# A change to a kernel

A Trainium2 kernel in raw Bass. Each change is traced through the code before it is run; then its result is given, and at the end why.

## The inputs

From the reference program:

~~~python
kernel_name = 'mk_gnn_ffn_d2_gnn_r8_e70db1'
~~~

The reference program's inputs, by name, type and shape:

~~~text
x: float32 [6250, 256]
src: int32 [206250]
dst: int32 [206250]
edge_type_500: int32 [206250]
L0_gnn_W1: float32 [256, 256]
L0_gnn_W2: float32 [256, 256]
L0_gnn_b: float32 [256]
L0_ffn_weight: float32 [256, 256]
L0_ffn_bias: float32 [256]
L1_gnn_relation_emb: float32 [500, 256]
L1_gnn_msg_w: float32 [4, 64, 64]
L1_gnn_msg_b: float32 [4, 64]
L1_gnn_upd_w: float32 [4, 64, 64]
L1_gnn_upd_b: float32 [4, 64]
L1_gnn_gate_w: float32 [1, 256]
L1_gnn_gate_b: float32 [1]
L1_ffn_attention_mask: float32 [8, 1, 1, 512]
L1_ffn_wr: float32 [256, 1]
L1_ffn_br: float32 [1]
L1_ffn_w1: float32 [256, 1024]
L1_ffn_b1: float32 [1024]
L1_ffn_w2: float32 [1024, 256]
L1_ffn_b2: float32 [256]
~~~

## The kernel

This version passes the check below. Parts that the changes do not touch are left out, as marked.

~~~python
import concourse.bass as bass
from concourse import mybir
from contextlib import ExitStack
from math import ceil, sqrt
F32 = mybir.dt.float32
BF16 = mybir.dt.bfloat16
F16 = mybir.dt.float16
I32 = mybir.dt.int32
ALU = mybir.AluOpType
ACT = mybir.ActivationFunctionType
AX = mybir.AxisListType.X
P = 128
N = 6250
D = 256
E = 206250
R = 500
H = 1024
NB = -(-N // P)
TAIL = N - (NB - 1) * P
W = 260
DW = D + 1
C = 35
WIN = C * P
SLOTS = NB * C
GRAN = 15
NP = 125
PER = E // NP
GROUPS = PER // GRAN
RG = 18
BURST = [6, 3]
MM = 6
MMS = -(-SLOTS // MM)
SG = 7
SPB = C // SG
BIN = 63
RB = 3
RANKS = -(-NB // RB)
BANKS = 4
RK = 4
RP = R // RK
BINS = -(-R // BIN)
PAIRS = BINS - 1
PT = 2 * BIN
TO_BIN = -(-(1 << 16) // BIN)
HT = H // P
HG = 30
HN = PER // HG
TC = -(-SLOTS // P)
TOP = N // 2 - 1
FFNS = -(-NB // 2)
LAST = 5 * (NB - 1)
OUT_OF_REACH = 1 << 13
DIGITS = 10
TRIALS = 7
COUNTS = DIGITS + 3
EPS = 1e-5
UT = E // NP
SK = 3
U = 7
def turns(b):
    n = (P if b < NB - 1 else TAIL) * E / N
    out = []
    for j in range(1, BINS):
        f = j * BIN / R
        spread = 4 * sqrt(n * f * (1 - f) + n * f * f)
        out.append((max(int((n * f - spread) // P), 0), min(ceil((n * f + spread) / P), C)))
    return out
def pairs(b, k):
    first = [0] + [lo for lo, hi in turns(b)]
    end = [hi for lo, hi in turns(b)] + [C]
    has = [c for c in range(BINS) if first[c] <= k < end[c]]
    odd = len(has) % 2 and has[-1] == PAIRS
    return list(range(has[0] - odd, has[-1] + 1, 2))
def visits(n):
    b, g = n // SPB, n % SPB
    out, at = [], 0
    for c in range(PAIRS):
        i = 0
        while i < SG:
            many = 0
            while i + many < SG and c in pairs(b, SG * g + i + many):
                many += 1
            if many:
                out.append((c, i, many, at))
                at += many
            i += many + 1
    return out
ROOM = max(at + many for n in range(NB * SPB) for c, first, many, at in visits(n))
class Chain:
    def __init__(self, eng, sem):
        self.eng, self.sem, self.n = eng, sem, 0
    def __call__(self, ins):
        self.n += 1
        ins.then_inc(self.sem, 1)
        self.eng.wait_ge(self.sem, self.n)
def program(nc, x, src, dst, etype, w1_0, w2_0, b_0, wf, bf, rel, msg_w, msg_b, upd_w, upd_b,
            gate_w, gate_b, wr, br, w1, b1, w2, b2, out):
    ctx = ExitStack()
    with ctx:
        def sb(name, shape, dt=F32):
            return ctx.enter_context(nc.sbuf_tensor(name, shape, dt))
        def sem(name):
            return ctx.enter_context(nc.semaphore(name))
        t1_d = nc.dram_tensor("t1_d", (NB * P, W), F32).ap()
        t2_d = nc.dram_tensor("t2_d", (NB * P, W), F32).ap()
        types_d = nc.dram_tensor("types_d", (RANKS * RB * C, P), F16).ap()
        relw_d = nc.dram_tensor("relw_d", (R, DW), F32).ap()
        acc_d = nc.dram_tensor("acc_d", (NB * P, W), F32).ap()
        X = sb("X", [P, NB, D])
        accf = sb("accf", [P, NB * W])
        work = sb("work", [P, 11404])
        srci = sb("srci", [P, SLOTS], I32)
        dstf = sb("dstf", [P, SLOTS])
        both = sb("both", [P, 12 * D])
        typ = sb("typ", [P, SLOTS + 1], F16)
        sel = both[:, 0:3 * SG * P].rearrange("p (h j e) -> p h j e", h=3, e=P)
        acc = accf[:, :].rearrange("p (b w) -> p b w", w=W)
        gath = work[:, 0:RG * W].rearrange("p (k w) -> p k w", w=W)
        o = RG * W
        types_w = work[:, o:o + SG * P].bitcast(F16).rearrange("p (h n) -> p h n", h=2)
        types = types_w[:, :, :].rearrange("p h (i e) -> p h i e", e=P)
        o += SG * P
        oht = work[:, o:o + ROOM * P].bitcast(BF16).rearrange("p (h v e) -> p h v e", h=2, e=P)
        RW = RB * C
        o = RG * W
        marked = work[:, o:o + BINS * RW // 2].bitcast(BF16).rearrange("p (b c k) -> p b c k", b=RB, c=BINS)
        o += BINS * RW // 2
        before = work[:, o:o + BINS * C].rearrange("p (c k) -> p c k", c=BINS)
        o += BINS * C
        good = work[:, o:o + RW]
        quarter = work[:, o + RW:o + 2 * RW]
        src_a = work[:, o + 2 * RW:o + 3 * RW].bitcast(I32)
        src_b = work[:, o + 3 * RW:o + 4 * RW].bitcast(I32)
        spot = work[:, o + 4 * RW:o + 5 * RW]
        o += 5 * RW
        spot_q = work[:, o:o + 2 * RW].rearrange("p (r w) -> p r w", r=2)
        o += 2 * RW
        spot_s = work[:, o:o + 2 * RW].rearrange("p (r w) -> p r w", r=2)
        o += 2 * RW
        load3 = work[:, o:o + 6 * RW].rearrange("p (r j w) -> p r j w", r=2, j=3)
        o += 6 * RW
        to_q = work[:, o:o + SG * P].bitcast(F16).rearrange("p (h i q) -> p h i q", h=2, q=P)
        o += SG * P
        to_s = work[:, o:o + SG * C].bitcast(BF16).rearrange("p (h i s) -> p h i s", h=2, s=C)
        o += SG * C
        to_s3 = work[:, o:o + 3 * SG * C].bitcast(F16).rearrange("p (h i j s) -> p h i j s", h=2, i=SG, j=3)
        o += 3 * SG * C
        sorted3 = work[:, o:o + (NB * 3 * C + 1) // 2].bitcast(F16)[:, 0:NB * 3 * C].rearrange("p (b j k) -> p b j k", j=3, k=C)
        assert o + (NB * 3 * C + 1) // 2 <= 11404
        o = 0
        feat = accf[:, o:o + 2 * D]
        o += 2 * D
        feat_t = accf[:, o:o + 2 * D]
        o += 2 * D
        xhat = accf[:, o:o + D]
        o += D
        embed = accf[:, o:o + 2 * D].rearrange("p (r d) -> p r d", r=2)
        o += 2 * D
        ffn = accf[:, o:o + D]
        o += D
        ffn_t = accf[:, o:o + D]
        o += D
        row = accf[:, o:o + 2 * W].rearrange("p (r w) -> p r w", r=2)
        o += 2 * W
        typf = accf[:, o:o + SLOTS]
        o += SLOTS
        word = accf[:, o:o + RW].bitcast(I32)
        o += RW
        types_h = accf[:, o:o + P].bitcast(F16).rearrange("p (r e) -> p r e", r=2)
        o += P
        turn_at = accf[:, o:o + PAIRS * NB].rearrange("p (b c) -> p b c", c=PAIRS)
        o += PAIRS * NB
        early = accf[:, o:o + PAIRS * NB].rearrange("p (b c) -> p b c", c=PAIRS)
        old = both[:, 3 * SG * P:3 * SG * P + W]
        zero = work[:, 11404 - W:11404]
        u_rows, u_rel, u_old = gath[0:NP, 0, :], gath[0:NP, 1, :], gath[0:NP, 2, :]
        u_edge = gath[0:NP, 3, :].bitcast(I32)[:, P:P + 3]
        u_dst = gath[0:NP, 3, :].bitcast(I32)[:, 0:NP]
        u_dstf, u_own = gath[0:NP, 4, 0:NP], gath[0:NP, 4, P:P + 1]
        src_n = work[0:NP, 0:PER].bitcast(I32)
        o = PER
        dst_n = work[0:NP, o:o + PER + 1].bitcast(I32)
        o += PER + 2
        hhi = work[0:NP, o:o + PER // 2].bitcast(BF16)
        o += PER // 2
        hlo = work[0:NP, o:o + PER // 2].bitcast(BF16)
        o += PER // 2
        ohlo = work[0:NP, o:o + HG * P].bitcast(BF16).rearrange("p (r l t) -> p r l t", r=2, l=P)
        o += HG * P
        ohhi = work[0:NP, o:o + HG * NB].bitcast(BF16).rearrange("p (r l t) -> p r l t", r=2, l=NB)
        lo_i = accf[0:NP, 0:PER].bitcast(I32)
        hi_i = accf[0:NP, PER:2 * PER].bitcast(I32)
        o = 2 * PER
        counted = accf[0:NP, o:o + HG * P // 2].bitcast(BF16).rearrange("p (l t) -> p l t", l=P)
        o += HG * P // 2
        wraw = accf[:, o:o + 3 * 2 * D].rearrange("p (m t i) -> p m t i", m=3, t=2)
        o += 3 * 2 * D
        cmp1 = accf[0:NP, o:o + (NB + 1) * GROUPS].rearrange("p (b g) -> p b g", g=GROUPS)
        typi = accf[:, o:o + SLOTS].bitcast(I32)
        descent = dstf[0:NP, 0:PER]
        rel_sb = sel[:, :, :, :].rearrange("p h j e -> p (h j e)")[:, 0:RK * DW].rearrange("p (k w) -> p k w", w=DW)
        dsti = dstf[:, :].bitcast(I32)
        o = RG * W + SG * P + ROOM * P
        f1 = work[:, o:o + 2 * H].rearrange("p (t n) -> p t n", t=2)
        o += 2 * H
        f2 = work[:, o:o + HT * D].rearrange("p (t n) -> p t n", t=HT)
        o += HT * D
        assert o + 320 <= 11404
        idle = [accf[:, NB * W - 320:NB * W].bitcast(BF16), work[:, o:o + 320].bitcast(BF16)]
        late = typ[:, :].bitcast(F32)
        sums = late[:, 0:DW]
        turned = late[:, DW + 1:DW + 1 + D]
        hat = late[:, DW + 1 + D:DW + 1 + 2 * D]
        fed_out = accf[:, 0:NB * D].rearrange("p (b d) -> p b d", d=D)
        relb = sb("relb", [P, 3, PAIRS, DW + 1], BF16)
        tid = sb("tid", [P, PAIRS])
        gw = sb("gw", [P, DW + 1])
        spare = both[:, 6 * D:12 * D].rearrange("p (r d) -> p r d", r=6)
        gprod = both[:, 10 * D:12 * D].rearrange("p (r d) -> p r d", r=2)
        gb = sb("gb", [P, 1])
        glog = sb("glog", [P, RK])
        ident = sb("ident", [P, P])
        ones = sb("ones", [P, P])
        iof = sb("iof", [P, P])
        iob = sb("iob", [P, P], BF16)
        w1s = sb("w1s", [P, 2, D])
        w2s = sb("w2s", [P, 2, D])
        wt = sb("wt", [P, 3, 2, D])
        b0s = sb("b0s", [P, D])
        bfs = sb("bfs", [P, D])
        mbs = sb("mbs", [P, D])
        ubs = sb("ubs", [P, D])
        st = sb("st", [P, 6])
        mean = sb("mean", [P, NB])
        rstd = sb("rstd", [P, NB])
        sm0 = sb("sm0", [P, NB])
        less = sb("less", [P, NB])
        sm1 = sb("sm1", [P, NB])
        rdeg = sb("rdeg", [P, NB])
        degu = sb("degu", [P, NB])
        has = sb("has", [P, NB])
        inq = sb("inq", [P, NB])
        mv = sb("mv", [P, 4])
        ssq = sb("ssq", [P, NB])
        b128 = sb("b128", [P, NB])
        ends = sb("ends", [P, GROUPS])
        cnt = sb("cnt", [P, NB + 2])
        starts = sb("starts", [P, NB + 1])
        gaps = sb("gaps", [P, NB])
        bad = sb("bad", [P, 1])
        start_i = sb("start_i", [P, NB], I32)
        unsorted = sb("unsorted", [P, 2], I32)
        hid = [w1s[:, 0, :], w1s[:, 1, :], w2s[:, 0, :], w2s[:, 1, :], wt[:, 0, 0, :], wt[:, 0, 1, :], b0s[:, :], bfs[:, :]]
        sqj = sb("sqj", [P, D])
        mixed = sqj[:, :]
        trib = sqj[:, 0:P // 2].bitcast(BF16)
        oneb = sqj[:, P // 2:P].bitcast(BF16)
        wrc = sb("wrc", [P, 2])
        brs = sb("brs", [P, 1])
        b1s = sb("b1s", [P, HT])
        b2s = sb("b2s", [P, D])
        tri = sb("tri", [P, P])
        valid = sb("valid", [P, NB])
        score = sb("score", [P, NB])
        keyed = sb("keyed", [P, NB])
        flag = sb("flag", [P, NB])
        tie = sb("tie", [P, NB])
        pick = sb("pick", [P, NB])
        shift = sb("shift", [P, DIGITS], I32)
        digit = sb("digit", [P, TRIALS], I32)
        digits = ends[:, 0:DIGITS * TRIALS].bitcast(I32).rearrange("p (i t) -> p i t", t=TRIALS)
        unit = sb("unit", [P, DIGITS])
        found = sb("found", [P, 1])
        trial = sb("trial", [P, TRIALS], I32)
        gain = sb("gain", [P, 1])
        gain_i = sb("gain_i", [P, 1], I32)
        reach = gprod[:, :, :].rearrange("p r d -> p (r d)")[:, 0:TRIALS * NB].rearrange("p (t b) -> p t b", b=NB)
        hits = sb("hits", [P, TRIALS])
        sign = sb("sign", [P, 1])
        want = sb("want", [P, 1])
        thr = sb("thr", [P, 1])
        need = sb("need", [P, 1])
        psE = ctx.enter_context(nc.psum_tensor("psE", [P, 4, 512], F32))
        psT = ctx.enter_context(nc.psum_tensor("psT", [P, 2, 512], F32))
        psY = ctx.enter_context(nc.psum_tensor("psY", [P, 2, 512], F32))
        psR = [psT[:, 0, :], psT[:, 1, :], psY[:, 0, :], psY[:, 1, :]]
        psA, psB = psE[:, 2, :], psE[:, 3, :]
        s_const = sem("s_const")
        s_pool = sem("s_pool")
        s_dve = sem("s_dve")
        s_pad = sem("s_pad")
        s_x = sem("s_x")
        s_src = sem("s_src")
        s_dst = sem("s_dst")
        s_w = sem("s_w")
        s_gw = sem("s_gw")
        s_oh = sem("s_oh")
        s_hl = sem("s_hl")
        s_hmm = sem("s_hmm")
        s_hist = sem("s_hist")
        s_cnt = sem("s_cnt")
        s_lo = sem("s_lo")
        s_tp = sem("s_tp")
        s_win = sem("s_win")
        s_esrc = sem("s_esrc")
        s_edst = sem("s_edst")
        s_etyp = sem("s_etyp")
        s_kneg = sem("s_kneg")
        s_wt = sem("s_wt")
        s_wc = sem("s_wc")
        s_sq = sem("s_sq")
        s_sqd = sem("s_sqd")
        s_typd = [sem(f"s_typd{k}") for k in range(2)]
        s_oht = sem("s_oht")
        s_rel = sem("s_rel")
        s_pause = sem("s_pause")
        s_rk = sem("s_rk")
        s_rp = sem("s_rp")
        s_pl = sem("s_pl")
        s_pair = sem("s_pair")
        s_split = sem("s_split")
        s_t1 = sem("s_t1")
        s_tq = sem("s_tq")
        s_t3 = sem("s_t3")
        s_sm = sem("s_sm")
        s_so = sem("s_so")
        s_idx = sem("s_idx")
        s_zero = sem("s_zero")
        s_zerod = sem("s_zerod")
        s_old = sem("s_old")
        s_feat = sem("s_feat")
        s_feat_tp = sem("s_feat_tp")
        s_feat_t = sem("s_feat_t")
        s_msg = sem("s_msg")
        s_embed = sem("s_embed")
        s_norm = sem("s_norm")
        s_var1 = sem("s_var1")
        s_std1 = sem("s_std1")
        s_ffn = sem("s_ffn")
        s_ffn_tp = sem("s_ffn_tp")
        s_ffn_t = sem("s_ffn_t")
        s_fed = sem("s_fed")
        s_var2 = sem("s_var2")
        s_std2 = sem("s_std2")
        s_row = sem("s_row")
        s_rowd = [sem(f"s_rowd{k}") for k in range(2)]
        s_typf = sem("s_typf")
        s_typ_tp = sem("s_typ_tp")
        s_typ_h = sem("s_typ_h")
        s_trow = sem("s_trow")
        s_arow = sem("s_arow")
        s_mean = sem("s_mean")
        s_scaled = sem("s_scaled")
        s_td = sem("s_td")
        s_sel = sem("s_sel")
        s_mm = sem("s_mm")
        s_ev = sem("s_ev")
        s_po = sem("s_po")
        s_sums_tp = sem("s_sums_tp")
        s_sums_t = sem("s_sums_t")
        s_bias = sem("s_bias")
        s_mix = sem("s_mix")
        s_upd = sem("s_upd")
        s_upd_tp = sem("s_upd_tp")
        s_upd_t = sem("s_upd_t")
        s_new = sem("s_new")
        s_var3 = sem("s_var3")
        s_std3 = sem("s_std3")
        s_hn = sem("s_hn")
        s_hn_tp = sem("s_hn_tp")
        s_hn_t = sem("s_hn_t")
        s_sc = sem("s_sc")
        s_score = sem("s_score")
        s_f1 = sem("s_f1")
        s_hid = sem("s_hid")
        s_f2 = sem("s_f2")
        s_y = sem("s_y")
        s_fw = sem("s_fw")
        s_hits = sem("s_hits")
        s_total = sem("s_total")
        s_done = sem("s_done")
        s_out = sem("s_out")
        s_relw = sem("s_relw")
        s_relwd = sem("s_relwd")
        s_turn = sem("s_turn")
        s_uzero = sem("s_uzero")
        s_uacc = sem("s_uacc")
        s_uto = sem("s_uto")
        s_uown = sem("s_uown")
        s_utile = sem("s_utile")
        s_usel = sem("s_usel")
        s_uprod = sem("s_uprod")
        s_umm = sem("s_umm")
        s_uadd = sem("s_uadd")
        s_tb = [sem(f"s_tb{h}") for h in range(2)]
        s_g = [sem(f"s_g{k}") for k in range(RG)]
        s_uload = [sem(f"s_uload{k}") for k in range(SK)]
        s_urows = [sem(f"s_urows{k}") for k in range(SK)]
        s_uold = [sem(f"s_uold{k}") for k in range(SK)]
        s_uput = [sem(f"s_uput{k}") for k in range(SK)]
        block = ctx.enter_context(nc.Block())
        def loads(layer, n):
            r = n % RG
            return layer * -(-(SLOTS - r) // RG) + n // RG + 1
        def summed(n):
            return n // SLOTS * MMS + -(-(n % SLOTS) // MM)
        def due(n, j):
            b = (n - j) // SPB
            return [b] if n >= j and (n - j) % SPB == 0 and b < NB else []
        def due3(n, j):
            return [r for r in range(RANKS) if n == SPB * (RB * r + blocks_of(r)) + j]
        def due2(n, j):
            return [(n - j) // (2 * SPB)] if n >= j and (n - j) % (2 * SPB) == 0 and (n - j) // (2 * SPB) < FFNS else []
        def pair_of(m):
            return range(2 * m, min(2 * m + 2, NB))
        def blocks_of(r):
            return min(RB, NB - RB * r)
        @block.sync
        def _(sp):
            firsts = [sp.alloc_register(f"first{k}") for k in range(U)]
            sp.wait_ge(s_pad, 1)
            sp.dma_start(src_n, src.rearrange("(p e) -> p e", e=PER)).then_inc(s_src, 16)
            sp.dma_start(dst_n[:, 0:PER], dst.rearrange("(p e) -> p e", e=PER)).then_inc(s_dst, 16)
            sp.dma_start(dst_n[0:NP - 1, PER:PER + 1], dst.rearrange("(p e) -> p e", e=PER)[1:NP, 0:1],
                         allow_slow_non_contiguous=True).then_inc(s_dst, 16)
            sp.dma_start(rel_sb[0:RP, :, 0:D], rel.rearrange("(k p) d -> p k d", k=RK)).then_inc(s_gw, 16)
            sp.dma_start(gw[:, 0:D], gate_w.broadcast_to([P, D])).then_inc(s_gw, 16)
            sp.dma_start(gb[:, :], gate_b.rearrange("(o d) -> o d", o=1).broadcast_to([P, 1])).then_inc(s_gw, 16)
            sp.dma_start(X[:, 0:NB - 1, :], x[0:(NB - 1) * P, :].rearrange("(b p) d -> p b d", p=P)).then_inc(s_x, 16)
            sp.dma_start(X[0:TAIL, NB - 1, :], x[(NB - 1) * P:N, :]).then_inc(s_x, 16)
            sp.wait_ge(s_tp, 1)
            for c in range(NB // U):
                sp.load(firsts, start_i[0:1, U * c:U * c + U])
                for k in range(U):
                    b = U * c + k
                    first = sp.snap(firsts[k], min_val=0, max_val=E - WIN)
                    for a, t, done in ((dst, dsti, s_edst), (src, srci, s_esrc), (etype, typi, s_etyp)):
                        sp.dma_start(t[:, C * b:C * b + C],
                                     a[bass.ds(first, WIN)].rearrange("(p k) -> p k", k=C)).then_inc(done, 16)
            def table():
                for c in range(NB // 7):
                    sp.wait_ge(s_trow, 4 * (c + 1))
                    sp.wait_ge(s_arow, 3 * (c + 1))
                    sp.dma_start(t1_d.rearrange("(b p) w -> p b w", p=P)[:, 7 * c:7 * c + 7, :],
                                 acc[:, 7 * c:7 * c + 7, :]).then_inc(s_td, 16)
            def load_old(layer, b):
                if b >= 1:
                    sp.wait_ge(s_mm, summed(layer * SLOTS + C * (b - 1) + MM))
                sp.dma_start(old[:, :], acc_d[P * b:P * b + P, :]).then_inc(s_old, 16)
            def store_row(b):
                sp.wait_ge(s_row, b + 1)
                sp.dma_start(t2_d[P * b:P * b + P, :], row[:, b % 2, :]).then_inc(s_rowd[b % 2], 16)
            def load_pair(c):
                q = min(PT, R - BIN * c)
                if c == 0:
                    sp.wait_ge(s_relwd, 16)
                else:
                    sp.wait_ge(s_split, c)
                sp.dma_start(gw[0:q, 0:DW], relw_d[BIN * c:BIN * c + q, :]).then_inc(s_pair, 16)
            def store_types(r):
                w = C * blocks_of(r)
                sp.wait_ge(s_typ_h, r + 1)
                sp.dma_start(types_d[RB * C * r:RB * C * r + w, :], types_h[0:w, r % 2, :]).then_inc(s_typd[r % 2], 16)
            def load_types(n):
                if n >= 2:
                    sp.wait_ge(s_oht, n - 1)
                sp.dma_start(types_w[0:PT, n % 2, :], types_d[SG * n:SG * n + SG, :].rearrange(
                    "(o s) e -> o (s e)", o=1).broadcast_to([PT, SG * P])).then_inc(s_tb[n % 2], 16)
            def unordered(layer):
                sp.load(any_drop, unsorted[0:1, layer:layer + 1])
                with sp.If_ne(any_drop, 0):
                    if layer == 1:
                        sp.wait_ge(s_uzero, 1)
                        sp.dma_start(acc_d.rearrange("(b p) w -> p b w", p=P),
                                     old[:, :].unsqueeze(1).broadcast_to([P, NB, W])).then_inc(s_uacc, 16)
                        sp.wait_ge(s_uacc, 16)
                    with sp.Fori(0, UT // SK) as i:
                        for k in range(SK):
                            e0 = (SK * i + k) * NP
                            for n, a in enumerate((src, dst, etype)):
                                sp.dma_start(u_edge[:, n:n + 1], a[bass.ds(e0, NP)].rearrange("(e o) -> e o", o=1),
                                             allow_slow_non_contiguous=True).then_inc(s_uload[k], 16)
                            sp.dma_start(u_dst, dst[bass.ds(e0, NP)].rearrange("(o e) -> o e", o=1).broadcast_to(
                                [NP, NP])).then_inc(s_uload[k], 16)
                            sp.wait_ge(s_uput[k], 16 * (layer * (UT // SK) + i) + 16)
                            sp.sem_inc(s_utile, 1)
            any_drop = sp.alloc_register("any_drop_sp")
            table()
            sp.wait_ge(s_relw, 1)
            sp.dma_start(relw_d.rearrange("(k p) d -> p k d", k=RK), rel_sb[0:RP, :, :]).then_inc(s_relwd, 16)
            sp.wait_ge(s_zerod, 16)
            unordered(0)
            sp.wait_ge(s_td, 16 * (NB // 7))
            load_old(0, 0)
            for b in range(NB + 2):
                if b % 4 == 3 and b // 4 < PAIRS:
                    load_pair(b // 4)
                if b + 1 < NB:
                    load_old(0, b + 1)
                if RB <= b < NB and b % RB == 0:
                    store_types(b // RB - 1)
                if b >= 2:
                    store_row(b - 2)
            store_types(RANKS - 1)
            sp.wait_ge(s_typd[0], 16 * -(-RANKS // 2))
            sp.wait_ge(s_typd[1], 16 * (RANKS // 2))
            sp.wait_ge(s_idx, 1)
            unordered(1)
            sp.dma_start(f1, w1.rearrange("(t p) n -> p t n", p=P)).then_inc(s_fw, 16)
            sp.dma_start(f2, w2.rearrange("(t p) n -> p t n", p=P)).then_inc(s_fw, 16)
            load_old(1, 0)
            load_types(0)
            load_types(1)
            for n in range(2, NB * SPB):
                if n % SPB == SPB - 1 and n // SPB + 1 < NB:
                    load_old(1, n // SPB + 1)
                load_types(n)
            for c in range(NB // 7):
                b0, full = 7 * c, min(7 * c + 7, NB - 1)
                sp.wait_ge(s_done, b0 + 7)
                sp.dma_start(out[b0 * P:full * P, :].rearrange("(b p) d -> p b d", p=P), X[:, b0:full, :]).then_inc(s_out, 16)
            sp.dma_start(out[(NB - 1) * P:N, :], X[0:TAIL, NB - 1, :]).then_inc(s_out, 16)
            sp.wait_ge(s_out, 16 * (NB // 7 + 1))
        @block.gpsimd
        def _(pool):
            pool.memset(ident[:, :], 0.0).then_inc(s_pool, 1)
            pool.memset(ones[:, :], 1.0).then_inc(s_const, 1)
            pool.iota(iof[:, :], [[1, P]], base=0, channel_multiplier=0, allow_small_or_imprecise_dtypes=True).then_inc(s_const, 1)
            pool.iota(iob[:, :], [[1, P]], base=0, channel_multiplier=0, allow_small_or_imprecise_dtypes=True).then_inc(s_const, 1)
            pool.iota(counted, [[1, P], [0, HG]], base=0, channel_multiplier=0, allow_small_or_imprecise_dtypes=True).then_inc(s_const, 1)
            pool.memset(tri[:, :], 1.0).then_inc(s_pool, 1)
            pool.iota(valid[:, :], [[P, NB]], base=0, channel_multiplier=1, allow_small_or_imprecise_dtypes=True).then_inc(s_const, 1)
            pool.iota(shift[:, :], [[-3, DIGITS]], base=3 * (DIGITS - 1), channel_multiplier=0).then_inc(s_const, 1)
            pool.iota(digit[:, :], [[1, TRIALS]], base=1, channel_multiplier=0).then_inc(s_const, 1)
            pool.iota(tid[:, :], [[BIN, PAIRS]], base=0, channel_multiplier=1, allow_small_or_imprecise_dtypes=True).then_inc(s_const, 1)
            pool.wait_ge(s_pool, 2)
            pool.affine_select(out=tri[:, :], in_=tri[:, :], compare_op=ALU.is_gt, fill=0.0, base=0,
                               pattern=[[1, P]], channel_multiplier=-1).then_inc(s_const, 1)
            pool.affine_select(out=ident[:, :], in_=ident[:, :], compare_op=ALU.not_equal, fill=1.0, base=0,
                               pattern=[[-1, P]], channel_multiplier=1).then_inc(s_const, 1)
            def gathers(layer, table):
                for n in range(SLOTS):
                    if n > 0 and n % BURST[layer] == 0:
                        pause = layer * (SLOTS // BURST[0]) + n // BURST[layer]
                        if pause > 1:
                            pool.wait_ge(s_pause, pause - 1)
                        pool.memset(idle[layer], 0.0).then_inc(s_pause, 1)
                    if n >= RG:
                        pool.wait_ge(s_mm, summed(layer * SLOTS + n - RG + 1))
                    pool.indirect_dma_start(gath[:, n % RG, :], None, table, bass.IndirectOffsetOnAxis(
                        ap=srci[:, n:n + 1], axis=0)).then_inc(s_g[n % RG], 16)
            any_drop = pool.alloc_register("any_drop_pool")
            def unordered(layer, table):
                pool.load(any_drop, unsorted[0:1, layer:layer + 1])
                with pool.If_ne(any_drop, 0):
                    with pool.Fori(0, UT // SK) as i:
                        for k in range(SK):
                            n = layer * (UT // SK) + i
                            pool.wait_ge(s_uload[k], 64 * n + 64)
                            pool.sem_inc(s_turn, 1)
                            if layer == 0:
                                pool.wait_ge(s_td, 16 * (NB // 7))
                            else:
                                pool.wait_ge(s_rowd[0], 16 * -(-NB // 2))
                                pool.wait_ge(s_rowd[1], 16 * (NB // 2))
                            pool.indirect_dma_start(u_rows, None, table, bass.IndirectOffsetOnAxis(
                                ap=u_edge[:, 0:1], axis=0)).then_inc(s_urows[k], 16)
                            if layer == 1:
                                pool.wait_ge(s_relwd, 16)
                                pool.indirect_dma_start(u_rel[:, 0:DW], None, relw_d, bass.IndirectOffsetOnAxis(
                                    ap=u_edge[:, 2:3], axis=0)).then_inc(s_urows[k], 16)
                            pool.wait_ge(s_uto, layer * UT + SK * i + k + 1)
                            pool.sem_inc(s_turn, 1)
                            if layer == 0:
                                pool.wait_ge(s_zerod, 16)
                            else:
                                pool.wait_ge(s_uacc, 16)
                            pool.indirect_dma_start(u_old, None, acc_d, bass.IndirectOffsetOnAxis(
                                ap=u_edge[:, 1:2], axis=0)).then_inc(s_uold[k], 16)
                            pool.wait_ge(s_uadd, layer * UT + SK * i + k + 1)
                            pool.sem_inc(s_turn, 1)
                            if layer == 0:
                                pool.wait_ge(s_zerod, 16)
                            else:
                                pool.wait_ge(s_uacc, 16)
                            pool.indirect_dma_start(acc_d, bass.IndirectOffsetOnAxis(ap=u_edge[:, 1:2], axis=0),
                                                    u_old, None).then_inc(s_uput[k], 16)
                    for k in range(SK):
                        pool.wait_ge(s_uput[k], 16 * (layer + 1) * (UT // SK))
            pool.wait_ge(s_esrc, 16 * NB)
            pool.wait_ge(s_td, 16 * (NB // 7))
            unordered(0, t1_d)
            gathers(0, t1_d)
            pool.wait_ge(s_idx, 1)
            pool.wait_ge(s_rowd[0], 16 * -(-NB // 2))
            pool.wait_ge(s_rowd[1], 16 * (NB // 2))
            unordered(1, t2_d)
            gathers(1, t2_d)
        @block.tensor
        def _(pe):
            pe.wait_ge(s_const, 10)
            pe.wait_ge(s_cnt, 1)
            nc.tensor.matmul(psY[:, 1, 0:NB + 2], ones[0:NP, :], cnt[0:NP, :], start=True, stop=True).then_inc(s_lo, 1)
            for n in range(HN):
                pe.wait_ge(s_oh, n + 1)
                for t in range(HG):
                    ins = nc.tensor.matmul(psY[:, 0, 0:NB], ohlo[:, n % 2, :, t], ohhi[:, n % 2, :, t],
                                           start=(n == t == 0), stop=(n == HN - 1 and t == HG - 1))
                ins.then_inc(s_hmm, 1)
                if n != HN // 2:
                    continue
                pe.wait_ge(s_kneg, 1)
                for m in range(3):
                    for it in range(2):
                        for ot in range(2):
                            ins = nc.tensor.transpose(psE[:, m, it * D + ot * P:it * D + ot * P + P],
                                                      wraw[:, m, ot, it * P:it * P + P], ident[:, :])
                ins.then_inc(s_wt, 1)
            pe.wait_ge(s_hmm, HN)
            pe.sem_inc(s_hist, 1)
            def relations(n):
                if n >= BANKS:
                    pe.wait_ge(s_po, n - BANKS + 1)
                g, i = n // SG, n % SG
                pe.wait_ge(s_oht, g + 1)
                mine = [(c, at + i - first) for c, first, size, at in visits(g) if first <= i < first + size]
                for c, at in mine:
                    for part in range(3):
                        ins = nc.tensor.matmul(psR[n % BANKS][:, 0:DW], oht[0:PT, g % 2, at, :], relb[0:PT, part, c, 0:DW],
                                               start=((c, part) == (mine[0][0], 0)), stop=((c, part) == (mine[-1][0], 2)))
                ins.then_inc(s_rel, 1)
            def aggregate(layer, n):
                b, k = n // C, n % C
                if k == 0:
                    if b >= 2:
                        pe.wait_ge(s_feat if layer == 0 else s_ev, b - 1)
                    pe.wait_ge(s_old, 16 * (layer * NB + b + 1))
                    nc.tensor.matmul(psE[:, b % 2, 0:DW], ident[:, :], old[:, 0:DW], start=True, stop=False)
                if k % SG == 0:
                    pe.wait_ge(s_sel, (layer * SLOTS + n) // SG + 1)
                if layer == 0:
                    pe.wait_ge(s_g[n % RG], 16 * loads(0, n))
                else:
                    pe.wait_ge(s_po, n + 1)
                third = (layer * SLOTS + n) // SG % 3
                ins = nc.tensor.matmul(psE[:, b % 2, 0:DW], sel[:, third, k % SG, :], gath[:, n % RG, 0:DW],
                                       start=False, stop=(k == C - 1))
                if n % MM == MM - 1 or n == SLOTS - 1:
                    ins.then_inc(s_mm, 1)
            def rank(b):
                pe.wait_ge(s_rk, b // RB + 1)
                if b >= 1:
                    pe.wait_ge(s_pl, b)
                if b >= 2 * RB:
                    pe.wait_ge(s_typ_h, b // RB - 1)
                mine = marked[:, b % RB, :, :].rearrange("p c k -> p (c k)")
                nc.tensor.matmul(psT[:, 0, 0:BINS * C], trib[:, :], mine, start=True, stop=True)
                nc.tensor.matmul(psT[:, 1, 0:BINS * C], oneb[:, :], mine, start=True, stop=True).then_inc(s_rp, 1)
            def move(b, k):
                n = SPB * b + k // SG
                if k % SG == 0:
                    pe.wait_ge(s_tq, n + 1)
                    pe.wait_ge(s_t3, n + 1)
                if k == 0 and b >= 2:
                    pe.wait_ge(s_so, b - 1)
                ins = nc.tensor.matmul(psY[:, b % 2, 0:3 * C], to_q[:, n % 2, k % SG, :],
                                       to_s3[:, n % 2, k % SG, :, :].rearrange("p j s -> p (j s)"),
                                       start=(k == 0), stop=(k == C - 1))
                if k % SG == SG - 1:
                    ins.then_inc(s_sm, 1)
            def first_pass():
                for i in range(RB):
                    rank(i)
                for n in range(NB * SPB + SPB + 6):
                    b, g = n // SPB, n % SPB
                    if n < NB * SPB:
                        for i in range(SG):
                            aggregate(0, SG * n + i)
                    for r in range(1, RANKS):
                        for i, j in zip(range(blocks_of(r)), (6, 9, 12)):
                            if n == SPB * RB * (r - 1) + j:
                                rank(RB * r + i)
                    if 0 < n <= NB * SPB:
                        for k in range(SG):
                            move((n - 1) // SPB, SG * ((n - 1) % SPB) + k)
                    for m in due(n, 10):
                        feed_forward(m)
                    for m in due(n, 9):
                        turn_ffn(m)
                    for m in due(n, 6):
                        messages(m)
                    for m in due(n, 5):
                        turn_features(m)
                    for r in due3(n, 4):
                        turn_types(r)
            def turn_features(b):
                pe.wait_ge(s_feat, b + 1)
                if b >= 1:
                    pe.wait_ge(s_ffn_t, b)
                for t in range(4):
                    ins = nc.tensor.transpose(psE[:, 2, t * P:t * P + P], feat[:, t * P:t * P + P], ident[:, :])
                ins.then_inc(s_feat_tp, 1)
            def messages(b):
                pe.wait_ge(s_feat_t, b + 1)
                if b >= 1:
                    pe.wait_ge(s_var2, b)
                for t in range(4):
                    ins = nc.tensor.matmul(psE[:, 3, 0:D], feat_t[:, t * P:t * P + P], (w1s if t < 2 else w2s)[:, t % 2, :],
                                           start=(t == 0), stop=(t == 3))
                ins.then_inc(s_msg, 1)
            def turn_ffn(b):
                pe.wait_ge(s_ffn, b + 1)
                pe.wait_ge(s_feat_t, b + 1)
                for t in range(2):
                    ins = nc.tensor.transpose(psE[:, 2, t * P:t * P + P], ffn[:, t * P:t * P + P], ident[:, :])
                ins.then_inc(s_ffn_tp, 1)
            def feed_forward(b):
                pe.wait_ge(s_ffn_t, b + 1)
                pe.wait_ge(s_embed, b + 1)
                nc.tensor.matmul(psE[:, 3, 0:D], ident[:, :], bfs[:, :], start=True, stop=False)
                for t in range(2):
                    ins = nc.tensor.matmul(psE[:, 3, 0:D], ffn_t[:, t * P:t * P + P], wt[:, 0, t, :],
                                           start=False, stop=(t == 1))
                ins.then_inc(s_fed, 1)
            def turn_types(r):
                w = C * blocks_of(r)
                pe.wait_ge(s_typf, r + 1)
                nc.tensor.transpose(psT[0:w, 0, 0:P], typf[:, RB * C * r:RB * C * r + w], ident[:, :]).then_inc(s_typ_tp, 1)
            def turn_sums(b):
                pe.wait_ge(s_ev, b + 1)
                if b >= 3 and b % 2 == 1:
                    pe.wait_ge(s_hid, 4 * ((b - 3) // 2) + 2)
                elif b >= 4:
                    pe.wait_ge(s_y, b - 3)
                elif b >= 1:
                    pe.wait_ge(s_upd_t, b)
                for t in range(2):
                    ins = nc.tensor.transpose(psA[:, t * P:t * P + P], sums[:, t * P:t * P + P], ident[:, :])
                ins.then_inc(s_sums_tp, 1)
# ... lines 740 to 753 left out
            def turn_update(b):
                pe.wait_ge(s_upd, b + 1)
                if b >= 1:
                    pe.wait_ge(s_hn_t, b)
                for t in range(2):
                    ins = nc.tensor.transpose(psA[:, t * P:t * P + P], mixed[:, t * P:t * P + P], ident[:, :])
                ins.then_inc(s_upd_tp, 1)
            def update(b):
                pe.wait_ge(s_upd_t, b + 1)
                if b >= 1:
                    pe.wait_ge(s_score, b)
                nc.tensor.matmul(psB[:, 0:D], ident[:, :], ubs[:, :], start=True, stop=False)
                for t in range(2):
                    ins = nc.tensor.matmul(psB[:, 0:D], turned[:, t * P:t * P + P], wt[:, 2, t, :],
                                           start=False, stop=(t == 1))
                ins.then_inc(s_new, 1)
            def turn_normed(b):
                pe.wait_ge(s_hn, b + 1)
                if b + 1 < NB:
                    pe.wait_ge(s_sums_t, b + 2)
                else:
                    pe.wait_ge(s_hid, 4 * ((NB - 3) // 2) + 2)
                for t in range(2):
                    ins = nc.tensor.transpose(psA[:, t * P:t * P + P], hat[:, t * P:t * P + P], ident[:, :])
                ins.then_inc(s_hn_tp, 1)
            def scores(b):
                pe.wait_ge(s_hn_t, b + 1)
                if b + 1 < NB:
                    pe.wait_ge(s_upd, b + 2)
                else:
                    pe.wait_ge(s_hid, 4 * ((NB - 3) // 2) + 4)
                for t in range(2):
                    ins = nc.tensor.matmul(psB[:, 0:1], fed_out[:, b, t * P:t * P + P], wrc[:, t:t + 1],
                                           start=(t == 0), stop=(t == 1))
                ins.then_inc(s_sc, 1)
# ... lines 789 to 856 left out
            def second_pass():
                for n in range(BANKS):
                    relations(n)
                told = 0
                for n in range(SLOTS):
                    aggregate(1, n)
                    if n + BANKS < SLOTS:
                        relations(n + BANKS)
                    if n % SG == SG - 1:
# ... lines 866 to 869 left out
            def total(i):
                pe.wait_ge(s_hits, i + 1)
                nc.tensor.matmul(psE[:, 0, 0:TRIALS], ones[:, :], hits[:, :], start=True, stop=True).then_inc(s_total, 1)
# ... lines 873 to 922 left out
        def _(act):
# ... lines 924 to 961 left out
            def places_out(b):
                act.wait_ge(s_sm, SPB * b + SPB)
                nc.scalar.copy(sorted3[:, b, :, :].rearrange("p j k -> p (j k)"), psY[:, b % 2, 0:3 * C]).then_inc(s_so, 1)
# ... lines 965 to 993 left out
            def features_turned(b):
                act.wait_ge(s_feat_tp, b + 1)
                if b >= 1:
                    act.wait_ge(s_msg, b)
                nc.scalar.copy(feat_t, psE[:, 2, 0:2 * D]).then_inc(s_feat_t, 1)
            def embed_norm(b):
                act.wait_ge(s_embed, b + 1)
                nc.scalar.activation(embed[:, 0, :], embed[:, 1, :], ACT.Square,
                                     accum_out=ssq[:, b:b + 1]).then_inc(s_norm, 1)
                act.wait_ge(s_norm, 2 * b + 1)
                nc.scalar.activation(ssq[:, b:b + 1], ssq[:, b:b + 1], ACT.Sqrt).then_inc(s_norm, 1)
            def deviation1(b):
                act.wait_ge(s_var1, b + 1)
                nc.scalar.activation(rstd[:, b:b + 1], rstd[:, b:b + 1], ACT.Sqrt).then_inc(s_std1, 1)
            def ffn_turned(b):
                act.wait_ge(s_ffn_tp, b + 1)
                if b >= 1:
                    act.wait_ge(s_fed, b)
                nc.scalar.copy(ffn_t, psE[:, 2, 0:D]).then_inc(s_ffn_t, 1)
            def deviation2(b):
                act.wait_ge(s_var2, b + 1)
                nc.scalar.activation(rstd[:, b:b + 1], rstd[:, b:b + 1], ACT.Sqrt).then_inc(s_std2, 1)
            def types_turned(r):
                w = C * blocks_of(r)
                act.wait_ge(s_typ_tp, r + 1)
                if r >= 2:
                    act.wait_ge(s_typd[r % 2], 16 * (r // 2))
                nc.scalar.copy(types_h[0:w, r % 2, :], psT[0:w, 0, 0:P]).then_inc(s_typ_h, 1)
            def sums_out(b):
                act.wait_ge(s_mm, summed(SLOTS + C * b + C))
                if b >= 1:
                    act.wait_ge(s_sums_tp, b)
                nc.scalar.copy(sums, psE[:, b % 2, 0:DW]).then_inc(s_ev, 1)
                act.wait_ge(s_ev, b + 1)
                if b >= 1:
                    act.wait_ge(s_upd_tp, b)
                nc.scalar.activation(mixed, mbs[:, :], ACT.Copy, scale=sums[:, D:DW]).then_inc(s_bias, 1)
            def sums_turned(b):
                act.wait_ge(s_sums_tp, b + 1)
                if b >= 1:
                    act.wait_ge(s_new, b)
                nc.scalar.copy(turned, psA[:, 0:D]).then_inc(s_sums_t, 1)
            def update_turned(b):
                act.wait_ge(s_upd_tp, b + 1)
                act.wait_ge(s_mix, b + 1)
                nc.scalar.copy(turned, psA[:, 0:D]).then_inc(s_upd_t, 1)
            def deviation3(b):
                act.wait_ge(s_var3, b + 1)
                nc.scalar.activation(rstd[:, b:b + 1], rstd[:, b:b + 1], ACT.Sqrt).then_inc(s_std3, 1)
            def normed_turned(b):
                act.wait_ge(s_hn_tp, b + 1)
                nc.scalar.copy(fed_out[:, b, :], psA[:, 0:D]).then_inc(s_hn_t, 1)
# ... lines 1046 to 1056 left out
            def fed_rows(b):
                act.wait_ge(s_f2, b + 1)
                act.wait_ge(s_score, b + 1)
                nc.scalar.activation(fed_out[:, b, :], (psA, psB)[b % 2][:, 0:D], ACT.Copy,
                                     scale=score[:, b:b + 1]).then_inc(s_y, 1)
# ... lines 1062 to 1091 left out
            act.dma_start(acc_d.rearrange("(b p) w -> p b w", p=P),
                          zero.unsqueeze(1).broadcast_to([P, NB, W])).then_inc(s_zerod, 16)
            first_pass()
            act.wait_ge(s_sq, 4)
# ... lines 1096 to 1098 left out
        def _(dve):
# ... lines 1100 to 1102 left out
            def root(t, ahead):
                roots[0] += 1
                ahead.then_inc(s_sq, 1)
                dve.wait_ge(s_sqd, roots[0])
                link(v.reciprocal(t, t))
            v.memset(X[:, NB - 1, :], 0.0)
            v.memset(dst_n[:, PER:PER + 1], 1 << 13).then_inc(s_pad, 1)
            v.memset(zero, 0.0).then_inc(s_zero, 1)
            dve.wait_ge(s_const, 10)
            link(v.tensor_scalar(starts[:, 0:NB], iof[:, 0:NB], float(P), None, ALU.mult))
# ... lines 1113 to 1136 left out
            for n in range(HN):
# ... lines 1138 to 1157 left out
                if n == HN * 3 // 4:
# ... lines 1159 to 1162 left out
                    dve.wait_ge(s_etyp, 16 * NB)
                    v.tensor_copy(typ[:, 0:SLOTS], typi)
            dve.wait_ge(s_hist, 1)
            root(degu[:, :], v.tensor_scalar(degu[:, :], psY[:, 0, 0:NB], 1.0, None, ALU.max))
# ... lines 1167 to 1195 left out
            def pick_edges(layer, b, g):
                n = (layer * NB + b) * SPB + g
                if n >= 3:
                    dve.wait_ge(s_mm, summed(SG * (n - 2)))
                k = C * b + SG * g
                for i in range(SG):
                    ins = v.tensor_scalar(sel[:, n % 3, i, :], iof[:, :], dstf[:, k + i:k + i + 1], None, ALU.is_equal)
                ins.then_inc(s_sel, 1)
            def one_hots(n):
                dve.wait_ge(s_tb[n % 2], 16 * (n // 2 + 1))
                if n >= 2:
                    dve.wait_ge(s_rel, SG * (n - 1))
                for c, first, many, at in visits(n):
                    ins = v.tensor_scalar(oht[0:PT, n % 2, at:at + many, :], types[0:PT, n % 2, first:first + many, :],
                                          tid[0:PT, c:c + 1], None, ALU.is_equal)
                ins.then_inc(s_oht, 1)
            def products(n):
                dve.wait_ge(s_rel, n + 1)
                dve.wait_ge(s_g[n % RG], 16 * loads(1, n))
                rows = gath[:, n % RG, 0:DW]
                v.tensor_tensor(rows, rows, psR[n % BANKS][:, 0:DW], ALU.mult).then_inc(s_po, 1)
            def parts(c):
                q = min(PT, R - BIN * c)
                dve.wait_ge(s_pair, 16 * (c + 1))
                for part in range(3):
                    ins = v.tensor_copy(relb[0:q, part, c, 0:DW], gw[0:q, 0:DW])
                    if part < 2:
                        link(ins)
                        link(v.tensor_tensor(gw[0:q, 0:DW], gw[0:q, 0:DW], relb[0:q, part, c, 0:DW], ALU.subtract))
                ins.then_inc(s_split, 1)
# ... lines 1226 to 1315 left out
            def features(b):
                link(v.tensor_scalar(xhat, X[:, b, :], mean[:, b:b + 1], rstd[:, b:b + 1], ALU.subtract, ALU.mult))
                dve.wait_ge(s_mm, summed(C * b + C))
                if b >= 1:
                    dve.wait_ge(s_feat_tp, b)
                v.tensor_copy(inq[:, b:b + 1], psE[:, b % 2, D:DW])
                v.tensor_scalar(has[:, b:b + 1], psE[:, b % 2, D:DW], 0.0, None, ALU.is_gt)
                v.scalar_tensor_tensor(feat[:, 0:D], psE[:, b % 2, 0:D], degu[:, b:b + 1], xhat, ALU.mult, ALU.add)
                v.scalar_tensor_tensor(feat[:, D:2 * D], psE[:, b % 2, 0:D], degu[:, b:b + 1], xhat,
                                       ALU.mult, ALU.mult).then_inc(s_feat, 1)
            def embeddings(b):
                dve.wait_ge(s_msg, b + 1)
                if b >= 1:
                    dve.wait_ge(s_norm, 2 * b)
                link(v.scalar_tensor_tensor(embed[:, 0, :], psE[:, 3, 0:D], has[:, b:b + 1], b0s[:, :], ALU.mult, ALU.add))
                v.scalar_tensor_tensor(embed[:, 1, :], embed[:, 0, :], 0.01, embed[:, 0, :],
                                       ALU.mult, ALU.max).then_inc(s_embed, 1)
            def spread(b, at):
                link(v.bn_stats(st[:, :], X[:, b, :]))
                link(v.bn_aggr(mv[:, at:at + 2], st[:, :]))
                return v.tensor_scalar(rstd[:, b:b + 1], mv[:, at + 1:at + 2], EPS, None, ALU.add)
            def residual(b):
                dve.wait_ge(s_norm, 2 * b + 2)
                link(v.tensor_scalar(ssq[:, b:b + 1], ssq[:, b:b + 1], 1e-12, None, ALU.max))
                link(v.reciprocal(ssq[:, b:b + 1], ssq[:, b:b + 1]))
                link(v.scalar_tensor_tensor(X[:, b, :], embed[:, 1, :], ssq[:, b:b + 1], X[:, b, :], ALU.mult, ALU.add))
                spread(b, 0).then_inc(s_var1, 1)
            def ffn_input(b):
                dve.wait_ge(s_std1, b + 1)
                if b >= 1:
                    dve.wait_ge(s_ffn_tp, b)
                link(v.reciprocal(rstd[:, b:b + 1], rstd[:, b:b + 1]))
                v.tensor_scalar(ffn, X[:, b, :], mv[:, 0:1], rstd[:, b:b + 1], ALU.subtract, ALU.mult).then_inc(s_ffn, 1)
            def fed(b):
                dve.wait_ge(s_fed, b + 1)
                link(v.tensor_tensor(X[:, b, :], X[:, b, :], psE[:, 3, 0:D], ALU.add))
                spread(b, 2).then_inc(s_var2, 1)
            def table_row(b):
                dve.wait_ge(s_std2, b + 1)
                if b >= 2:
                    dve.wait_ge(s_rowd[b % 2], 16 * (b // 2))
                v.tensor_copy(mean[:, b:b + 1], mv[:, 2:3])
                v.tensor_copy(row[:, b % 2, D:W], degu[:, b:b + 1].broadcast_to([P, W - D]))
                link(v.reciprocal(rstd[:, b:b + 1], rstd[:, b:b + 1]))
                link(v.tensor_tensor(rdeg[:, b:b + 1], rstd[:, b:b + 1], degu[:, b:b + 1], ALU.mult))
                v.tensor_scalar(row[:, b % 2, 0:D], X[:, b, :], mean[:, b:b + 1], rdeg[:, b:b + 1],
                                ALU.subtract, ALU.mult).then_inc(s_row, 1)
# ... lines 1363 to 1389 left out
            def updated(b):
                if b >= 1:
                    dve.wait_ge(s_hn_tp, b)
                link(v.tensor_scalar(hat, X[:, b, :], mean[:, b:b + 1], rstd[:, b:b + 1], ALU.subtract, ALU.mult))
                dve.wait_ge(s_mix, b + 1)
                v.scalar_tensor_tensor(mixed, psB[:, 0:D], inq[:, b:b + 1], hat, ALU.mult, ALU.add).then_inc(s_upd, 1)
            def renewed(b):
                dve.wait_ge(s_new, b + 1)
                rows = X[:, b, :].rearrange("p (c a) -> p c a", a=4)
                link(v.tensor_tensor(rows, rows, psB[:, 0:D].rearrange("p (a c) -> p c a", a=4), ALU.add))
                spread(b, 0).then_inc(s_var3, 1)
            def last_normed(b):
                dve.wait_ge(s_std3, b + 1)
                link(v.reciprocal(rstd[:, b:b + 1], rstd[:, b:b + 1]))
                v.tensor_scalar(hat, X[:, b, :], mv[:, 0:1], rstd[:, b:b + 1], ALU.subtract, ALU.mult).then_inc(s_hn, 1)
                v.tensor_scalar(mv[:, 2:3], mv[:, 0:1], rstd[:, b:b + 1], None, ALU.mult)
                link(v.tensor_scalar(mv[:, 3:4], rstd[:, b:b + 1], 1.0, None, ALU.add))
                v.tensor_scalar(X[:, b, :], X[:, b, :], mv[:, 3:4], mv[:, 2:3], ALU.mult, ALU.subtract)
            def scored(b):
                dve.wait_ge(s_sc, b + 1)
                v.tensor_scalar(score[:, b:b + 1], psB[:, 0:1], brs[:, :], None, ALU.add).then_inc(s_score, 1)
            def after_group(n):
                for m in due(n, 14):
                    scored(m)
                for m in due(n, 8):
                    updated(m)
                for m in due(n, 10):
                    renewed(m)
                for m in due(n, 11):
                    last_normed(m)
            def second_pass():
                picked = looked = told = 0
                for n in range(SLOTS):
                    while looked <= min(n + 7, SLOTS - 1) // SG:
                        one_hots(looked)
                        looked += 1
                    while picked <= min(n + 7, SLOTS - 1) // SG:
                        pick_edges(1, picked // SPB, picked % SPB)
                        picked += 1
# ... lines 1429 to 1513 left out
_INS = ['x', 'src', 'dst', 'edge_type_500', 'L0_gnn_W1', 'L0_gnn_W2', 'L0_gnn_b', 'L0_ffn_weight', 'L0_ffn_bias',
        'L1_gnn_relation_emb', 'L1_gnn_msg_w', 'L1_gnn_msg_b', 'L1_gnn_upd_w', 'L1_gnn_upd_b', 'L1_gnn_gate_w',
        'L1_gnn_gate_b', 'L1_ffn_wr', 'L1_ffn_br', 'L1_ffn_w1', 'L1_ffn_b1', 'L1_ffn_w2', 'L1_ffn_b2']
def kernel(**inputs):
# ... lines 1518 to 1522 left out
    for name in _INS:
        a = _np.ascontiguousarray(inputs[name])
        arrays[f"in_{name}"] = a
        args.append(nc.dram_tensor(f"in_{name}", a.shape, mybir.dt.from_np(a.dtype), kind="ExternalInput").ap())
    args.append(nc.dram_tensor("out_0", (N, D), F32, kind="ExternalOutput").ap())
# ... lines 1528 to 1531 left out
~~~

## The check

Each version is built for the chip and then run in the instruction-level simulator with its race detector on. The run must end, and the outputs must be finite and agree with the reference within bounds. A version can fail by a data race, a semaphore race, a deadlock, NaN or inf, wrong values, a read of memory that it has not written, or a refusal by the build. The simulator fills memory that was never written with NaN and refuses most reads of bytes that still belong to an earlier tile.

## Change 1, to the kernel above

~~~diff
--- before.py
+++ after.py
@@ -26,9 +26,9 @@
 NP = 125
 PER = E // NP
 GROUPS = PER // GRAN
-RG = 18
-BURST = [6, 3]
-MM = 6
+RG = 14
+BURST = [7, 3]
+MM = 7
 MMS = -(-SLOTS // MM)
 SG = 7
 SPB = C // SG
@@ -108,7 +108,7 @@
         acc_d = nc.dram_tensor("acc_d", (NB * P, W), F32).ap()
         X = sb("X", [P, NB, D])
         accf = sb("accf", [P, NB * W])
-        work = sb("work", [P, 11404])
+        work = sb("work", [P, 10540])
         srci = sb("srci", [P, SLOTS], I32)
         dstf = sb("dstf", [P, SLOTS])
         both = sb("both", [P, 12 * D])
@@ -146,7 +146,7 @@
         to_s3 = work[:, o:o + 3 * SG * C].bitcast(F16).rearrange("p (h i j s) -> p h i j s", h=2, i=SG, j=3)
         o += 3 * SG * C
         sorted3 = work[:, o:o + (NB * 3 * C + 1) // 2].bitcast(F16)[:, 0:NB * 3 * C].rearrange("p (b j k) -> p b j k", j=3, k=C)
-        assert o + (NB * 3 * C + 1) // 2 <= 11404
+        assert o + (NB * 3 * C + 1) // 2 <= 10540
         o = 0
         feat = accf[:, o:o + 2 * D]
         o += 2 * D
@@ -172,7 +172,7 @@
         o += PAIRS * NB
         early = accf[:, o:o + PAIRS * NB].rearrange("p (b c) -> p b c", c=PAIRS)
         old = both[:, 3 * SG * P:3 * SG * P + W]
-        zero = work[:, 11404 - W:11404]
+        zero = work[:, 10540 - W:10540]
         u_rows, u_rel, u_old = gath[0:NP, 0, :], gath[0:NP, 1, :], gath[0:NP, 2, :]
         u_edge = gath[0:NP, 3, :].bitcast(I32)[:, P:P + 3]
         u_dst = gath[0:NP, 3, :].bitcast(I32)[:, 0:NP]
@@ -205,7 +205,7 @@
         o += 2 * H
         f2 = work[:, o:o + HT * D].rearrange("p (t n) -> p t n", t=HT)
         o += HT * D
-        assert o + 320 <= 11404
+        assert o + 320 <= 10540
         idle = [accf[:, NB * W - 320:NB * W].bitcast(BF16), work[:, o:o + 320].bitcast(BF16)]
         late = typ[:, :].bitcast(F32)
         sums = late[:, 0:DW]
~~~

### Trace

1. The diff, hunk by hunk.
   - Constants: `RG` 18→14 (ring slots of `gath`, the `s_g` list, every `o = RG * W` base), `BURST[0]` 6→7 (spacing of `pool.memset(idle[layer])`, counted on `s_pause`), `MM` 6→7 (spacing of `s_mm` increments, `MMS`, `summed`).
   - `work`: 11404→10540 words per partition.
   - Assertion after `sorted3`: new bound 10540.
   - `zero`: moves to `work[:, 10280:10540]`.
   - Assertion after `f2`: new bound 10540. `idle[1]` follows `f2`.

2. Derived numbers. NB = 49, C = 35, SLOTS = 1715, SG = 7, SPB = 5, BINS = 8, RW = 105, PER = 1650, HG = 30. The new ring takes 14·260 = 3640 words (it was 4680). 1715 = 7·245 exactly, so MMS = 245 (it was 286).

3. Does the ranking area fit? From 3640: `marked` 420→4060, `before` 280→4340, five RW rows→4865, `spot_q`→5075, `spot_s`→5285, `load3`→5915, `to_q`→6811, `to_s`→7056, `to_s3`→7791, `sorted3` 2573→10364. The bound is 10540, so the assertion holds.

4. Does the second-layer area fit? 3640 + 896 + 128·ROOM + 2048 + 2048 + 320 = 8952 + 128·ROOM. The old total was 9992 + 128·ROOM ≤ 11404, so ROOM ≤ 11 and the new total is at most 10360. It fits, and `idle[1]` stays inside `work`.

5. The histogram area does not depend on RG: `src_n` 0..1650, `dst_n` to 3302, `hhi` to 4127, `hlo` to 4952, `ohlo` to 8792, `ohhi` to 8792 + 1470 = 10262. Does it touch `zero`, which is memset early and read by the DMA into `acc_d`? `zero` begins at 10280, 18 words beyond. There is no overlap.

6. `sorted3` (7791..10364) overlaps `zero` by 84 words, in its last blocks. Its writer `places_out` follows `move`, which follows `aggregate(0, ...)`. That waits on `s_old`, and `load_old(0, 0)` is issued after `sp.wait_ge(s_zerod, 16)`. The full 16 means the DMA has read `zero`, as the Trainium skill's DMA page says of a completed count. Closed.

7. The bases at RG·W now lie over `hhi` and `hlo` (`marked` 3640..4060). The pass that writes `marked` (`marks`) is left out, so its exact wait is not visible. The old `marked` at 4680 already lay over `hlo` and `ohlo`, areas of the same phase. No printed line shows a failure here. The second-layer `load_types` stands after `sp.wait_ge(s_idx, 1)`. The `u_` views use slots 0 to 4, below 14.

8. Are the `s_mm` counts right? The increment is `if n % MM == MM - 1 or n == SLOTS - 1`: n = 6, 13, ..., 1714. Since 1714 % 7 = 6, the last is a single increment, giving 245 per layer, equal to MMS. `summed(C*b+C)` is 5(b+1); for b = 48 the argument 1715 gives 1·245 + 0 = 245. For layer 1's last block, `summed(3430)` = 490. These are all reached.

9. Can the ring starve? Gather 14 waits `summed(1)` = 1, which needs aggregates 0..6 and gathers 0..6 only. Gather 20 waits `summed(7)` = 1. Gather 21 waits `summed(8)` = 2, which needs gathers up to 13. At n = 1714 the wait is `summed(1701)` = 243, slots up to 1700. Every wait covers slot n−14, and none needs a gather not yet issued. No cycle and no overwrite.

10. `load_old(layer, b)` waits `summed(35(b-1)+7)` = 5(b−1)+1 within its layer, the increment after aggregate k = 6 of block b−1. The read of `old` is at k = 0, so it is covered. `pick_edges` at n = 3 waits `summed(7)` = 1, and in general n−2 whole groups, so the third being rewritten has been read. The `s_g` totals use `loads`, which follows RG: for r = 0, ceil(1715/14) = 123 first-layer loads, matching n = 0, 14, ..., 1708.

11. `s_pause` is the remaining counter. The lines are `if n > 0 and n % BURST[layer] == 0:`, `pause = layer * (SLOTS // BURST[0]) + n // BURST[layer]`, `pool.wait_ge(s_pause, pause - 1)` and `pool.memset(idle[layer], 0.0).then_inc(s_pause, 1)`.
   - Layer 0, n = 7: pause 1, no wait, count becomes 1.
   - n = 14: pause 2, wait for 1, met. Count 2.
   - n = 854: pause 122, wait for 121, met.
   - Last: the largest multiple of 7 below 1715 is 1708, pause 244, wait for 243. Count 244.
   n = 1715 is outside `range(SLOTS)`.

12. Layer 1's offset is `SLOTS // BURST[0]` = 1715 // 7 = 245, one more than the 244 memsets of layer 0. At n = 3 pause = 245 + 1 = 246, so the wait is for `s_pause` ≥ 245. The count is 244, and the next increment sits on the memset directly behind that wait, on the same queue.
   With BURST[0] = 6, 1715 // 6 = 285, and the multiples 6..1710 number 285. The first layer-1 wait was for 285 and was met, because 6 does not divide 1715.

13. Could another increment fill the gap? The printed Pool program has `s_pause` only in `gathers`, and `unordered` has none. Some lines of other engines are left out, but the numbering in `gathers` counts precisely its own memsets. No printed line supplies a 245th.

14. What then stands still? Pool has issued layer-1 gathers 0, 1, 2 and holds before gather 3. `products(3)` waits `s_g[3]` for 16·loads(1, 3), which needs gather 3. `aggregate(1, 3)` waits `s_po`, and the output stores wait `s_done`. The run cannot end.

15. Weighing. Space, overlaps, `s_mm` and ring reuse all close on printed lines; the unseen wait before `marked` is only a possibility. The pause counter is short by one on every schedule, since it depends on counts alone. The forecast is a hang at Pool's first pause of the second layer.

Verdict before the run: it deadlocks (chance of passing: 3 in 100).

### Result

The version deadlocked.

~~~text
DeadlockException: Deadlock detected!
simulate(): machine quiescent with 14 timeline(s) still parked — deadlock:
  Core 0: PL waits for an instruction of its own.
  The program has branches, so an instruction said to be still to come may never run.
  Core 0: PL is stuck at I-8939 (Memset, kernel.py:547): s_pause (Sem129) is 244 and must be >= 245. PL I-8939 (Memset, kernel.py:547) would add 1, but PL is stuck at it; 570 more instructions would add to it.
  Core 0: ACT is stuck at I-47616 (TensorCopy, kernel.py:1026): s_mm (Sem170) is 245 and must be >= 250. PE I-26150 (Matmult, kernel.py:646) would add 1, but comes 15 instructions after I-26129, where PE is stuck; 244 more instructions would add to it.
  Core 0: DVE is stuck at I-59032 (TensorTensor, kernel.py:1216): s_g3 (Sem214) is 1968 and must be >= 1984. PL I-8942 (DMACopy, kernel.py:550) would add 16, but comes
~~~

## Trying a fix

Step 12 found it. PL is parked at its own memset with `s_pause` at 244, needing 245: `SLOTS // BURST[0]` is 245, and only 244 memsets precede. `BURST = [7, 3]` set it off. The offset must count positive multiples below `SLOTS`, as the loop does.

~~~diff
--- before.py
+++ after.py
@@ -542,5 +542,5 @@
                 for n in range(SLOTS):
                     if n > 0 and n % BURST[layer] == 0:
-                        pause = layer * (SLOTS // BURST[0]) + n // BURST[layer]
+                        pause = layer * ((SLOTS - 1) // BURST[0]) + n // BURST[layer]
                         if pause > 1:
                             pool.wait_ge(s_pause, pause - 1)
~~~

`(SLOTS - 1) // BURST[0]` is 1714 // 7 = 244, so the first pause of layer 1 waits for 244, which is met, and each later wait asks for the memset just before it. Space totals do not move. ACT's wait for `s_mm` 250 should follow once gathers resume. The remaining risk is an overlap or wait in left-out second-layer lines that the hang hid; the printed ring, `s_mm` and area arithmetic makes that unlikely. Chance of passing: 88 in 100.

The patched version passed the check.

The pass confirms that the offset was the fault and that the second layer's gathers complete with the ring, burst and `MM` as changed; the patched version was not run on a chip. The patch cures the count: each pause again waits for exactly the memsets issued before it, with no order added. It gives up nothing of the change. `loads` and `summed` count with ceilings over slots from 0 and need no such mending.

## Why change 1 failed

A wait for at least a count can be met only if that many increments can happen without passing the wait itself. Here all of them sit on Pool's own queue, so they must stand before it. `floor(SLOTS / BURST[0])` equals the number of positive multiples below `SLOTS` only when the burst does not divide `SLOTS`, and that alone protected these lines.

A chip would hang as well (not run): the Trainium skill's page on debugging hangs lists unsatisfiable semaphore waits as a cause.

The trace in hindsight. The forecast was right, by the real cause. Steps 11 and 12 decided it, and both hold. The message bears out step 13, since the stuck memset and the 570 more instructions it counts are together the 571 memsets of layer 1 (n = 3 to 1713 by threes), and step 14, since DVE is stuck on `s_g3` at 1968 = 16·123.

One detail of step 7 is loose: `marked` at 3640..4060 lies wholly inside `hhi` (3302..4127), and it is `before` (4060..4340) that reaches into `hlo`; nothing in the forecast rests on it. Step 7 also left the wait before `marked` open because `marks` is not printed. The patched version has the same layout and passed the check, which settles that doubt for the simulator only.

To carry over. When a burst length or loop count changes, recount a semaphore offset carried into a second pass against the increments the first pass really issues, above all where the new length divides the count exactly and the loop skips n = 0.
